# A change to a kernel

A Trainium2 kernel in raw Bass. Each change is traced through the code before it is run; then its result is given, and at the end why.

## The inputs

From the reference program:

~~~python
kernel_name = 'mk_prb_d2_jaxref_r8_09b2d6'
~~~

The reference program's inputs, by name, type and shape:

~~~text
L0_attn_x: float32 [8, 512, 128]
L0_attn_norm_w: float32 [128]
L0_attn_Wq: float32 [128, 128]
L0_attn_Wk: float32 [128, 128]
L0_attn_Wv: float32 [128, 128]
L0_attn_Wqf: float32 [8, 16]
L0_attn_Wkf: float32 [8, 16]
L0_attn_Wout: float32 [256, 128]
L0_ffn_w1_w: float32 [512, 128]
L0_ffn_w1_s: float32 [512]
L0_ffn_w2_w: float32 [512, 128]
L0_ffn_w2_s: float32 [512]
L0_ffn_h1_w: float32 [512, 512]
L0_ffn_h1_s: float32 [512]
L0_ffn_h2_w: float32 [512, 512]
L0_ffn_h2_s: float32 [512]
L0_ffn_w3_w: float32 [128, 512]
L0_ffn_w3_s: float32 [128]
L1_attn_Wq: float32 [128, 128]
L1_attn_bq: float32 [128]
L1_attn_Wk: float32 [128, 128]
L1_attn_bk: float32 [128]
L1_attn_Wv: float32 [128, 128]
L1_attn_bv: float32 [128]
L1_attn_Wo: float32 [128, 128]
L1_attn_bo: float32 [128]
L1_attn_ln_gamma: float32 [128]
L1_attn_ln_beta: float32 [128]
L1_ffn_Wg: float32 [8, 128]
L1_ffn_W1: float32 [8, 128, 512]
L1_ffn_b1: float32 [8, 512]
L1_ffn_W2: float32 [8, 512, 128]
L1_ffn_b2: float32 [8, 128]
~~~

## The kernel

This version passes the check below. Parts that the changes do not touch are left out, as marked.

~~~python
from contextlib import ExitStack
import math
import concourse.bass as bass
from concourse import mybir
F32 = mybir.dt.float32
F32R = mybir.dt.float32r
BF16 = mybir.dt.bfloat16
I32 = mybir.dt.int32
U32 = mybir.dt.uint32
ALU = mybir.AluOpType
ACT = mybir.ActivationFunctionType
AX_X = mybir.AxisListType.X
P = 128
NB, T = 8, 512
FIRST, LAST = 0, NB - 1
NT = T // P
H, D = 16, 8
G, HG = 4, 4
ROWS = 32
SG, SH = H // 2, 2
# ... lines 21 to 23 left out
SLOTS_Q, SLOTS_K = ((0, 3, 1), (3, 5, 1), (5, 6, 1)), ((1, 6, 2), (0, 5, 4), (2, 3, 1))
ONE_PAIR = 1.0 + 0x3F80 / 2 ** 23
FC = 4
E = 8
WIN = 64
WQ = P + WIN
LIN, CAUSAL, SLIDE = range(3)
# ... lines 31 to 40 left out
LOW = 2 * NT * WQ
SENT, FETCHED, PLACED = 3 * 16, SH * 16, 2 * SH * 16
# ... lines 43 to 52 left out
FULL = -(-((NB - 1) * T - E * (P - 1)) // P)
REST = TILES - FULL
# ... lines 55 to 83 stand in the diff
    units, a = [], 0
    def score(a):
        n = a % PAIRS
        if a < PAIRS:
            return [LIN_UNITS[n]] + ([f"rows{LIN}_{LIN_TURN[n]}"] if n in LIN_TURN else [])
        return ([CAUSAL_UNITS[n]] if before else []) + ([f"rows{LIN}_1"] if n == 15 else []) +\
            ([f"cols{LIN}"] if n == 21 else []) + ([f"rows{CAUSAL}_{CAUSAL_TURN[n]}"] if before and n in CAUSAL_TURN else []) +\
            (["slide_max"] if n == turned_at(before) else [])
    for d, (kind, n) in enumerate(maxima(before)):
# ... lines 93 to 96 left out
        units += [(SMAX_UNITS if kind == "smax" else CMAX_UNITS)[n]]
# ... lines 98 to 104 left out
def slide_order(before, this, after):
    units = []
    for n in range(len(SLIDE_UNITS)):
# ... lines 108 to 110 left out
        units += ["q1", "k1"] if n == 8 and after else []
        units += [f"rows{CAUSAL}_1"] if n == 10 and before else []
        units += ["qm1"] if n == 10 and after else []
        units += [f"cols{CAUSAL}"] if n == 13 and before else []
        units += [f"{which}{c}" for c in range(FC) for which in ("gate", "up")] if n == GATES_AT and after else []
# ... lines 116 to 134 stand in the diff
    return ROUTED + (AT_MAXIMA - ROUTED) * (n + 1) // PAIRS
LISTED, LISTED_REST = {3: 0, 7: 1, 10: 2}, {3: 0, 8: 1, 13: 2}
def tail_order():
    units = ["prefix"]
    def score(n):
        return [CAUSAL_UNITS[n]] + ([f"rows{CAUSAL}_{CAUSAL_TURN[n]}"] if n in CAUSAL_TURN else [])
    for n in range(PAIRS):
        units += [CMAX_UNITS[n]] + (["gatesT"] if n == 15 else []) + (["causal_max0"] if n == HALF else [])
    units += ["causal_max1"]
    for n in range(PAIRS):
        units += score(n)
    return units + [f"rows{CAUSAL}_1", f"cols{CAUSAL}", "mixed_causal"]
PARTS = {"opening": (False, False, True), "first": (False, True, True), "steady": (True, True, True), "last": (True, True, False),
         "tail": (True, False, False)}
TIMES = {"opening": 1, "first": 1, "steady": NB - 2, "last": 1, "tail": 1}
BANKS = 7
# ... lines 151 to 156 left out
def places_of(part, units):
    at, done, place, ring = 0, [0] * BANKS, {}, BANKS
    over = -len(units) % BANKS
    passed = {"hT1": over} if units[0] == "hT1" else dict.fromkeys(("h1_1", "h1_2", "h1_3", "h2_0", "h2_1", "h2_2")[:over], 1) if "h1_1" in units else {}
    for unit in units:
        if part == "tail" or (part, unit) == ("last", f"rows{SLIDE}_1"):
            ring = TAIL_BANKS
        at += passed.get(unit, 0)
        place[unit] = at % ring, done[at % ring]
        done[at % ring] += 1
# ... lines 167 to 172 stand in the diff
    done = 0
    for other in PARTS:
        if other == part:
            return done
        done += units_in(other, bank) * TIMES[other]
SHAPES = {
    "x": (NB, T, P), "wq": (P, P), "wqT": (P, P), "wk": (P, P), "wv": (P, P), "wqfT": (16, P), "wkfT": (16, P),
    "wout": (2, P, P), "norm_w": (P, 1),
    "w1T": (P, T), "w2T": (P, T), "h1T": (T, T), "h2T": (T, T), "w3T": (T, P),
    "s1": (P, FC), "s2": (P, FC), "sh1": (P, FC), "sh2": (P, FC), "s3": (P,),
# ... lines 183 to 188 left out
def build(nc, dram, out):
    with ExitStack() as ctx:
# ... lines 191 to 194 left out
        wq, wk, wv, wqm = (sb(n, [P, P]) for n in ("wq_s", "wk_s", "wv_s", "wqm_s"))
# ... lines 196 to 202 left out
        s1, s2, sh1, sh2 = (sb(n + "_s", [P, FC]) for n in ("s1", "s2", "sh1", "sh2"))
# ... lines 204 to 210 left out
        earlier = sb("earlier_s", [P, E * E])
# ... lines 212 to 249 left out
        hidden_c = [probs[:, 2 + c // 3, T * (c % 3):T * (c % 3 + 1)] for c in range(FC)]
        spare = sb("spare", [P, T // 2])
        masked = [x.bitcast(BF16)[:, T * n:T * (n + 1)]
# ... lines 253 to 261 left out
        wqT, blocks, bdm = (probs[:, 0, P * n:P * (n + 1)] for n in range(3))
        causal_f, slide_f = x1[:, 0, :], x1[:, 1:3, :].rearrange("p a n -> p (a n)")[:, 0:WQ]
        s3 = y[:, 0, :]
        wqfT, wkfT = (probs[0:16, 1, P * n:P * (n + 1)] for n in range(2))
        bank = [pb(f"bank{i}") for i in range(BANKS)]
# ... lines 267 to 295 left out
        S = {name: ctx.enter_context(nc.semaphore(name)) for name in counts}
        def due(name, sequence, count):
            (b, ahead), each = sequence, counts[name]
            return b * each + (ahead * each + count)
# ... lines 300 to 315 left out
        def bank_of(run, unit):
            return bank[PLACE[run[0]][unit][0]]
# ... lines 318 to 337 left out
        def slots_view(name, n):
            first, behind, step = (SLOTS_K if name in ("k1", "k2") else SLOTS_Q)[n]
            return by_slot(name)[:, first:behind:step, :]
        def slots_src(name, n):
            first, behind, step = (SLOTS_K if name in ("k1", "k2") else SLOTS_Q)[n]
            return parts_of[name][n].unsqueeze(1).to_broadcast([P, len(range(first, behind, step)), T])
        @block.sync
        def _(sp):
# ... lines 346 to 375 left out
            def send(sequence, name, n):
                sem = ("high", "mid", "low")[n]
                sp.wait_ge(S[f"{sem}_{name}"], due(f"{sem}_{name}", sequence, 1))
                sp.dma_start(slots_view(name, n), slots_src(name, n)).then_inc(S[f"sent_{name}"], 16)
# ... lines 380 to 389 left out
            def fetch_sent(sequence, name):
                sp.wait_ge(S[f"sent_{name}"], due(f"sent_{name}", sequence, SENT))
                fetch(name)
# ... lines 393 to 402 left out
            def store(run, result_of):
                sp.wait_ge(taken_sem(run, "mixed_causal"), taken_at(run, "mixed_causal"))
                sp.dma_start(out_v[result_of], y[:, :, :]).then_inc(S["stored"], 16)
# ... lines 406 to 410 left out
            def body(run, before, this, after):
# ... lines 412 to 416 left out
                if this:
                    place_max(run, "slide_max", mrow_s, Q1, "placed_s")
# ... lines 419 to 446 stand in the diff
                    if before:
                        sp.wait_ge(S["heads_out1"], due("heads_out1", (b, -1), G))
                    if after:
                        if part == "first":
                            sp.wait_ge(S["keys2_cleared"], 1)
                        sp.wait_ge(S["sent_k2"], due("sent_k2", (b, 0), SENT))
                        fetch("k2", LOWER)
                        fetch_sent((b, 0), "q2")
                        fetch("k2", UPPER, "upper")
                    else:
                        load_tiles(XB, XB + 2)
                        for name in ("k2", "q2"):
                            sp.wait_ge(S[f"sent_{name}"], due(f"sent_{name}", (b, 0), SENT))
                        for half, sem in ((LOWER, "slots"), (UPPER, "upper")):
                            fetch("k2", half, sem)
                            fetch("q2", half, sem)
# ... lines 463 to 488 left out
            def load_experts():
                done = ("steady", LAST - 1)
                sp.wait_ge(full_sem(done, "h1_3"), full_at(done, "h1_3"))
# ... lines 492 to 512 left out
        def _(pe):
# ... lines 514 to 538 left out
            def dense_low(run, unit, layer, c, terms=range(3 * FC)):
                w, w_low, x, x_low = layer
                to = bank_of(run, unit) if terms[0] else to_bank(run, unit)
# ... lines 542 to 546 left out
            def scores_into(run, unit, parts):
                to = to_bank(run, unit)
                for at, left, right in parts:
                    mm = pe.matmul(to[:, at:at + right.shape[1]], left, right, start=True, stop=True, skip_group_check=True)
                mm.then_inc(full_sem(run, unit), 1)
# ... lines 552 to 559 stand in the diff
            def causal_max(run, n):
                def part(h, j, at):
                    return at, q_part(Q2, h, P * j, P), K2b[:, h, 0:P * (j + 1)]
                p, u = n // 5, n % 5
                h = 2 * p + u // 2
                if u == 4:
                    parts = [part(2 * p, 1, 0), part(2 * p + 1, 1, 256)]
                else:
                    parts = [part(h, 2, 0), part(h, 0, 384)] if u % 2 else [part(h, 3, 0)]
                scores_into(run, CMAX_UNITS[n], parts)
            def tri_scores(run, units, keys, buf, n):
                def part(h, j, at):
                    return at, keys[:, h, P * j:P * (j + 1)], q_part(buf, h, P * j, TRI_N[j])
                p, u = n // 5, n % 5
                h = 2 * p + u // 2
                if u == 4:
                    parts = [part(2 * p, 2, 0), part(2 * p + 1, 2, 256)]
                else:
                    parts = [part(h, 1, 0), part(h, 3, 384)] if u % 2 else [part(h, 0, 0)]
                scores_into(run, units[n], parts)
            def slide_scores(run, n):
                h, parts = n // 2, []
# ... lines 582 to 584 left out
            def weigh(sequence, kind, g, other=None):
# ... lines 586 to 589 left out
                else:
                    pe.wait_ge(S[f"masked{kind}"], due(f"masked{kind}", sequence, 2 * g + 2))
                if g == 2:
                    pe.wait_ge(S[f"heads_copied{kind}"], due(f"heads_copied{kind}", sequence, 1))
                elif g == 0 and other:
                    pe.wait_ge(S[f"heads_copied{other[0]}"], due(f"heads_copied{other[0]}", other[1], G // 2))
# ... lines 596 to 615 left out
            def causal(run, sequence, n):
                if run[0] == "tail" and n == HALF:
                    pe.wait_ge(S["placed_last"], PLACED)
                elif n % HALF == 0:
                    pe.wait_ge(S["placed_c"], due("placed_c", sequence, PLACED * (n // HALF + 1)))
                tri_scores(run, CAUSAL_UNITS, K2b, Q2, n)
            def mix_causal(run):
                wait_taken(run, f"cols{CAUSAL}")
# ... lines 624 to 629 left out
            def mix_first(run):
                for kind in (LIN, SLIDE):
                    wait_taken(run, f"cols{kind}")
# ... lines 633 to 657 left out
            def pairs_stage(run, before):
# ... lines 659 to 666 left out
                def beside_causal(n):
# ... lines 668 to 679 left out
                    if n == turned_at(before):
                        turn_max(run, "slide_max", mx_s[:, :], SMAX_UNITS[-1])
                pe.wait_ge(S["slots_k1"], due("slots_k1", now, FETCHED))
                pe.wait_ge(S["upper_k1"], due("upper_k1", now, FETCHED))
                pe.wait_ge(S["slots_qm1"], due("slots_qm1", now, 16))
                a = 0
                for d, (kind, n) in enumerate(maxima(before)):
                    while a < scores_by(before, d):
                        linear(a) if a < PAIRS else beside_causal(a - PAIRS)
                        a += 1
                    if d == third_at(before):
# ... lines 691 to 698 stand in the diff
                    if (kind, n) == ("cmax", HALF):
                        pe.wait_ge(S["upper_k2"], due("upper_k2", previous, FETCHED))
                    slide_max(run, n) if kind == "smax" else causal_max(run, n)
# ... lines 702 to 707 left out
                while a < 2 * PAIRS:
                    beside_causal(a - PAIRS)
                    a += 1
            def slide_stage(run, before, this, after):
                _, b = run
                now, nxt, previous = (b, 0), (b, 1), (b, -1)
                if this:
                    pe.wait_ge(S["placed_s"], due("placed_s", now, PLACED))
                for n in range(len(SLIDE_UNITS)):
                    if this:
                        slide_scores(run, n)
                    if n == 4 and after:
                        pe.wait_ge(S["hrow1"], due("hrow1", nxt, 1))
                        turn(run, "hT1", lambda t: hrow[:, t, :])
                    if n == 7 and after:
                        pe.wait_ge(S["xn1"], due("xn1", nxt, 1))
# ... lines 724 to 732 left out
                    if n == 10 and after:
                        if not this:
                            pe.wait_ge(S["setup_done"], 1)
                        project(run, "qm1", wqm[:, :], hT[:, :])
                    if n in SLIDE_WEIGH and this:
                        weigh(now, SLIDE, SLIDE_WEIGH[n], (CAUSAL, previous) if before else (LIN, now))
# ... lines 739 to 746 left out
                            project(run, f"up{c}", w2T[:, c * P:(c + 1) * P], xnT[:, :])
                    if n == 18 and before:
# ... lines 749 to 754 stand in the diff
                    wait_taken(run, f"up{c}")
                whole = h1T_whole, h2T_whole
                dense(run, "h1_0", whole[0], hidden_a, 0)
                dense(run, "h1_1", whole[0], hidden_a, 1)
                project_rows(run, "v1", hT, wv[:, :])
                dense(run, "h1_2", whole[0], hidden_a, 2)
                dense(run, "h1_3", whole[0], hidden_a, 3)
                for c in range(FC):
                    wait_taken(run, f"h1_{c}")
# ... lines 764 to 769 stand in the diff
                layer1, layer2 = (h1T, low_h1, high_a, parts_a), (h2T, low_h2, high_b, parts_b)
                if after:
# ... lines 772 to 775 left out
                    project_rows(run, "v1", hT, wv[:, :])
                    pe.wait_ge(S["a_low"], due("a_low", now, FC))
                    dense_low(run, "h1_0", layer1, 0, range(2 * FC, 3 * FC))
# ... lines 779 to 801 stand in the diff
                    run_tiles(0, MIXED)
                pe.wait_ge(S["hrow2"], due("hrow2", now, 1))
# ... lines 804 to 809 stand in the diff
                if not after:
                    run_tiles(MIXED, QUERIED)
                pe.wait_ge(S["xn2"], due("xn2", now, 1))
                turn(run, "xnT2", lambda t: xn[:, t, :])
                project_rows(run, "v2", hT, wv1[:, :])
                if after:
                    dense_low(run, "h2_3", layer2, 3)
                wait_taken(run, "xnT2")
                project_rows(run, "logits", xnT, wgT[:, :], E)
                if not after:
                    run_tiles(QUERIED, ROUTED)
            def tail_stage(run):
# ... lines 822 to 824 left out
                for n in range(PAIRS):
                    if n == 0:
                        pe.wait_ge(S["slots_k2"], due("slots_k2", previous, FETCHED))
                        pe.wait_ge(S["slots_q2"], due("slots_q2", previous, 16))
                    if n == HALF:
                        pe.wait_ge(S["upper_k2"], due("upper_k2", previous, FETCHED))
# ... lines 831 to 875 left out
            def begin_tiles(run):
                for at in range(TAIL_BANKS, BANKS):
# ... lines 878 to 881 left out
            def run_tiles(first, behind):
                for i in range(first, behind):
                    if i + 2 < K2 * TILES:
                        tile_turn(i + 2)
                    if i + 1 < K2 * TILES:
# ... lines 887 to 895 stand in the diff
            pairs_stage(("first", FIRST), False)
# ... lines 897 to 909 left out
        def _(act):
# ... lines 911 to 918 left out
            def probs_from(run, unit, to, func, scale, bias, n=512):
                act.wait_ge(full_sem(run, unit), full_at(run, unit))
                bank = bank_of(run, unit)[:, 0:n]
                if len(to.shape) == 3:
                    bank = bank.rearrange("p (a n) -> p a n", a=2)
                return act.activation(to, bank, func, scale=scale, bias=bias).then_inc(taken_sem(run, unit), 1)
# ... lines 925 to 930 left out
            def tri_unit(run, units, slot, n, func, scale, bias):
                half, u = n % 5 // 2, n % 5
# ... lines 933 to 937 left out
            def copy_heads(sequence, kind, pair):
                act.wait_ge(S[f"heads_out{kind}"], due(f"heads_out{kind}", sequence, 2 * pair + 2))
                act.activation(ot[:, :], heads[:, :], ACT.Identity).then_inc(S[f"heads_copied{kind}"], 1)
            def gelu(run, unit, to, scale):
                evacuate(run, unit, to, ACT.Gelu, scale=scale).then_inc(taken_sem(run, unit), 1)
# ... lines 943 to 972 left out
            def slide_stage(run, before, this, after):
                _, b = run
                now, nxt, previous = (b, 0), (b, 1), (b, -1)
# ... lines 976 to 1001 left out
            def dense_stage(run, this, after):
                part, b = run
                now = (b, 0)
                if after:
# ... lines 1006 to 1010 left out
                    for c in range(FC):
# ... lines 1012 to 1022 stand in the diff
                    evacuate(run, "hT2", hT[:, :], ACT.Identity, scale=gamma[:, 0:1], bias=beta[:, 0:1]).then_inc(taken_sem(run, "hT2"), 1)
# ... lines 1024 to 1029 stand in the diff
                    act.wait_ge(S["high_q2"], due("high_q2", now, 1))
                    act.dma_start(slots_view("q2", 0), slots_src("q2", 0)).then_inc(S["sent_q2"], 16)
# ... lines 1032 to 1039 stand in the diff
                        run_tiles(MIXED, ROUTED)
                if after:
                    if not this:
                        gelu(run, "h2_2", hidden_c[2], sh2[:, 2:3])
                    gelu(run, "h2_3", hidden_c[3], sh2[:, 3:4])
# ... lines 1045 to 1085 left out
        def _(pool):
            def mask_tri(run, sequence, kind, units, p):
# ... lines 1088 to 1095 left out
                pool.affine_select(out=last, in_=last, compare_op=ALU.is_ge, fill=0.0, base=0,
                                   pattern=[[0, 2], [1, P]], channel_multiplier=-1).then_inc(S[f"masked{kind}"], 1)
# ... lines 1098 to 1143 left out
            def split_rest(sequence, names):
                for name in names:
                    pool.wait_ge(S[f"rest_{name}"], due(f"rest_{name}", sequence, 1))
                    pool.tensor_copy(parts_of[name][1], rest_of[name]).then_inc(S[f"mid_{name}"], 1)
                for name in names:
                    pool.wait_ge(S[f"mid_{name}"], due(f"mid_{name}", sequence, 1))
                    pool.tensor_tensor(parts_of[name][2], rest_of[name], parts_of[name][1], ALU.subtract).then_inc(S[f"low_{name}"], 1)
            def wait_whole(last):
                opening = ("opening", -1)
                pool.wait_ge(full_sem(opening, last), full_at(opening, last))
# ... lines 1154 to 1182 left out
            def body(run, before, this, after):
                _, b = run
                now, nxt, previous = (b, 0), (b, 1), (b, -1)
                for p in range(H // 2):
                    mask_tri(run, now, LIN, LIN_UNITS, p)
                    if before and p >= 2:
                        send_row(previous, p - 2)
# ... lines 1190 to 1196 stand in the diff
                        if p < 2:
                            send_row(previous, H // 2 - 2 + p)
                for p in range(H // 2):
# ... lines 1200 to 1207 stand in the diff
                    pool.wait_ge(S["stored"], due("stored", now, 0))
                pool.tensor_tensor(y[:, :, :], x1[:, :, :], bo1[:, :].unsqueeze(1).to_broadcast([P, NT, P]), ALU.add)\
# ... lines 1210 to 1257 left out
            pool.tensor_tensor(w3T[:, :, :], w3T[:, :, :], s3.unsqueeze(1).to_broadcast([P, FC, P]), ALU.mult).then_inc(S["w3_scaled"], 1)
            send_after()
            wait_whole("h1_3")
# ... lines 1261 to 1278 left out
        def _(dve):
# ... lines 1280 to 1298 left out
            def first_stats(sequence):
                dve.wait_ge(S["x_loaded"], due("x_loaded", sequence, 16))
                stats(sequence, 1, x_in, EPS_RMS)
            def take(run, unit, to, view=lambda x: x[:, :]):
                dve.wait_ge(full_sem(run, unit), full_at(run, unit))
                dve.tensor_copy(to, view(bank_of(run, unit))).then_inc(taken_sem(run, unit), 1)
            def split_rest(run, sequence, name, bias=None):
                high, rest = parts_of[name][0], rest_of[name]
                dve.wait_ge(S[f"high_{name}"], due(f"high_{name}", sequence, 1))
                if bias is None:
                    ins = dve.tensor_tensor(rest, bank_of(run, name)[:, :], high, ALU.subtract)
                else:
                    ins = dve.scalar_tensor_tensor(out=rest, in0=bank_of(run, name)[:, :], scalar=bias, in1=high, op0=ALU.add, op1=ALU.subtract)
                ins.then_inc(taken_sem(run, name), 1)
                dve.wait_ge(taken_sem(run, name), taken_at(run, name))
                dve.sem_inc(S[f"rest_{name}"], 1)
# ... lines 1315 to 1317 left out
            def take_v1(run):
                dve.wait_ge(full_sem(run, "v1"), full_at(run, "v1"))
                to, heads_in = V1.rearrange("p t a i c -> p (t a) i c"), bank_of(run, "v1")[:, :].rearrange("p (n b i d) -> p n b i d", b=2, i=HG, d=D)
                for b in range(2):
                    first = (D + 1) * (b + 1)
                    last = dve.tensor_copy(to[:, :, :, first:first + D], heads_in[:, :, b])
                last.then_inc(taken_sem(run, "v1"), 1)
            def take_v2(run):
                dve.wait_ge(full_sem(run, "v2"), full_at(run, "v2"))
                heads_in = bank_of(run, "v2")[:, :].rearrange("p (t g i d) -> p t g i d", t=NT, g=G, d=D)
                bias = bv1[:, :].rearrange("p (g i d) -> p g i d", g=G, d=D)
                for g in range(G):
                    first = (D + 1) * (g % 2 + 1)
# ... lines 1331 to 1349 stand in the diff
                def to_of(h, j):
# ... lines 1351 to 1355 left out
                if u == 4:
                    parts = [part(2 * p, 1, 0), part(2 * p + 1, 1, 256)]
                else:
                    parts = [part(h, 2, 0), part(h, 0, 384)] if u % 2 else [part(h, 3, 0)]
                row_max(run, CMAX_UNITS[n], parts)
            def negate_max(run, unit, mrow, sem, sequence, nth):
                dve.wait_ge(full_sem(run, unit), full_at(run, unit))
                top = bank_of(run, unit)[0:mrow.shape[0], 0:P]
                dve.tensor_scalar(mrow[:, 0, :], top, -1.0, None, ALU.mult).then_inc(S[sem], 1)
# ... lines 1365 to 1367 left out
            def copy_heads(sequence, kind, pair):
                dve.wait_ge(S[f"heads_out{kind}"], due(f"heads_out{kind}", sequence, 2 * pair + 2))
                dve.tensor_copy(ot[:, :], heads[:, :]).then_inc(S[f"heads_copied{kind}"], 1)
# ... lines 1371 to 1393 left out
            def shift_logits(run, now):
                dve.wait_ge(taken_sem(run, "logits"), taken_at(run, "logits"))
# ... lines 1396 to 1420 left out
            def weigh_experts(now):
# ... lines 1422 to 1426 left out
                dve.tensor_tensor(gates[:, :, :], exs[:, :, :], rsum[:, :].unsqueeze(2).to_broadcast([P, NT, E]), ALU.mult).then_inc(S["gated"], 1)
# ... lines 1428 to 1522 left out
            def gate(run, c, to):
                dve.wait_ge(taken_sem(run, f"gate{c}"), taken_at(run, f"gate{c}"))
                dve.wait_ge(full_sem(run, f"up{c}"), full_at(run, f"up{c}"))
                dve.scalar_tensor_tensor(out=to, in0=bank_of(run, f"up{c}")[:, :], scalar=s2[:, c:c + 1],
                                         in1=hidden_a[c], op0=ALU.mult, op1=ALU.mult).then_inc(taken_sem(run, f"up{c}"), 1)
# ... lines 1528 to 1530 left out
            def low_hidden(run, now, c):
                dve.wait_ge(S["b_high"], due("b_high", now, c + 1))
                dve.wait_ge(taken_sem(run, f"h1_{c}"), taken_at(run, f"h1_{c}"))
                dve.tensor_tensor(parts_b[c], whole_b[:, c, :], high_b[c].bitcast(F32), ALU.subtract).then_inc(S["b_low"], 1)
            def take_gates(run):
                take(run, "gatesT", gatesT[0:E, :], lambda x: x[0:E, :])
            def pairs_stage(run, before, after):
                _, b = run
                now, previous = (b, 0), (b, -1)
                def beside_scores(a):
                    n = a % PAIRS
                    if a in LIN_TURN:
                        divide_rows(run, now, LIN, LIN_TURN[a])
                    if a == PAIRS + 15:
# ... lines 1545 to 1547 left out
                    if a == PAIRS + 21:
                        take(run, f"cols{LIN}", attnT[:, LIN, :])
                    if a >= PAIRS and n in CAUSAL_TURN and before:
# ... lines 1551 to 1558 stand in the diff
                        beside_scores(a)
                        a += 1
                    if d == third_at(before):
# ... lines 1562 to 1564 left out
                        dve.tensor_tensor(xs[:, :, :], bank_of(run, "third_layer")[:, :].rearrange("p (t n) -> p t n", n=P), xa[:, :, :], ALU.add)\
                            .then_inc(taken_sem(run, "third_layer"), 1)
                    slide_max(run, n) if kind == "smax" else causal_max(run, n)
# ... lines 1568 to 1578 left out
            def slide_stage(run, before, this, after):
                _, b = run
                now, nxt, previous = (b, 0), (b, 1), (b, -1)
                if before and after:
                    normalize(nxt, 1, x_in)
                for n in range(len(SLIDE_UNITS)):
# ... lines 1585 to 1607 left out
                    if n == 26 and this:
                        divide_rows(run, now, SLIDE, 0)
# ... lines 1610 to 1615 left out
                if this:
                    mask_middle(run, H // 2 - 1)
            def dense_stage(run, this, after):
# ... lines 1619 to 1645 stand in the diff
                        for i in range(2):
# ... lines 1647 to 1652 stand in the diff
                    split_rest(run, now, "q2", bq1[:, 0:1])
                    split_low(now, "k2")
                    split_low(now, "q2")
                    if not after:
                        run_tiles(MIXED, QUERIED)
                    take(run, "xnT2", xnT[:, :])
                    take_v2(run)
                    take(run, "logits", lg[:, :, :], lambda x: x[:, 0:NT * E].rearrange("p (t e) -> p t e", e=E))
# ... lines 1661 to 1664 left out
            def tail_stage(run):
# ... lines 1666 to 1692 left out
                take(run, f"cols{CAUSAL}", attnT[:, CAUSAL, :])
# ... lines 1694 to 1696 left out
            def run_tiles(first, behind):
                for i in range(first + 2, min(behind + 2, K2 * TILES)):
                    stage_tile(i)
                    take_xT(i)
            first_stats((0, 0))
            dve.memset(heads[:, :], 0.0)
            dve.memset(mx_c[:, :], 0.0)
# ... lines 1704 to 1713 stand in the diff
            dve.wait_ge(S["gate_weights"], 16 * GATE_LOADS)
            dve.wait_ge(S["cleared"], 1)
            dve.tensor_copy(causal_neg[:, T - P:T], causal_f)
# ... lines 1717 to 1722 stand in the diff
            dense_stage(("first", FIRST), True, True)
            for b in range(1, LAST):
# ... lines 1725 to 1731 left out
def lay_out(i):
# ... lines 1733 to 1742 left out
    return {
        "x": c(i["L0_attn_x"]), "wq": c(i["L0_attn_Wq"]), "wqT": c(np.transpose(i["L0_attn_Wq"])), "wk": c(i["L0_attn_Wk"]),
        "wv": c(i["L0_attn_Wv"]), "wqfT": c(np.tile(np.transpose(i["L0_attn_Wqf"]), (1, H))),
        "wkfT": c(np.tile(np.transpose(i["L0_attn_Wkf"]), (1, H))), "wout": c(np.reshape(i["L0_attn_Wout"], (2, P, P))),
# ... lines 1747 to 1770 left out
~~~

## The check

Each version is built for the chip and then run in the instruction-level simulator with its race detector on. The run must end, and the outputs must be finite and agree with the reference within bounds. A version can fail by a data race, a semaphore race, a deadlock, NaN or inf, wrong values, a read of memory that it has not written, or a refusal by the build. The simulator fills memory that was never written with NaN and refuses most reads of bytes that still belong to an earlier tile.

## Change 1, to the kernel above

~~~diff
--- before.py
+++ after.py
@@ -55,29 +55,36 @@
 READY = K2 * FULL
 def tri_units(tag):
     return [f"{tag}{u}" for p in range(H // 2) for u in (f"{2 * p}a", f"{2 * p}b", f"{2 * p + 1}a", f"{2 * p + 1}b", f"_{p}")]
+def slide_unit(n):
+    return "ab"[n % 2], n // 2
 def slide_units(tag):
-    return [f"{tag}{h}{u}" for h in range(H) for u in "ab"]
+    return [tag + "{}{}".format(*slide_unit(n)) for n in range(2 * H)]
 GROUP = 10
 PAIRS = G * GROUP
 LIN_UNITS, CMAX_UNITS, CAUSAL_UNITS = tri_units("lin"), tri_units("cmax"), tri_units("causal")
 SMAX_UNITS, SLIDE_UNITS = slide_units("smax"), slide_units("slide")
 HALF = PAIRS // 2
-AHEAD, LEAD = 12, 8
+EARLY, AHEAD, LEAD = 10, 8, 10
 def maxima(before):
-    sliding = [("smax", n) for n in range(len(SMAX_UNITS))]
+    sliding = [("smax", n) for n in range(EARLY, len(SMAX_UNITS))]
     return sliding[:AHEAD] + [("cmax", n) for n in range(PAIRS)] + sliding[AHEAD:] if before else sliding
+SCORED = AHEAD + PAIRS + 10
 def scores_by(before, d):
     if not before:
-        return 8 + (PAIRS - 8) * d // (len(SMAX_UNITS) - 1)
-    return LEAD * d // AHEAD if d < AHEAD else LEAD + 61 * (d + 1 - AHEAD) // 60
+        return 8 + (PAIRS - 8) * d // (len(SMAX_UNITS) - EARLY - 1)
+    if d < AHEAD:
+        return LEAD * d // AHEAD
+    return min(LEAD + (PAIRS + HALF - LEAD) * (d - AHEAD) // (SCORED - AHEAD), 2 * PAIRS)
 def third_at(before):
-    return 8 if before else 0
+    return 4 if before else 0
 def turned_by(d):
     return {AHEAD + HALF + 2: 0, AHEAD + PAIRS + 2: 1}.get(d)
 LIN_WEIGH, LIN_TURN = {16: 0, 26: 1, 36: 2}, {33: 0}
 CAUSAL_WEIGH, CAUSAL_TURN = {16: 0, 26: 1, 36: 2}, {33: 0}
 GATES_AT = len(SLIDE_UNITS) // 2 - 1
 SLIDE_WEIGH, SLIDE_TURN = {12: 0, 20: 1}, {25: 0}
+def stats_at(before):
+    return 24 if before else 0
 def turned_at(before):
     return 31 if before else 0
 def pairs_order(before):
@@ -116,19 +123,28 @@
         units += ["mixed_causal"] if n == 18 and before else []
         units += [f"rows{SLIDE}_{SLIDE_TURN[n]}"] if n in SLIDE_TURN and this else []
     return units
+EARLY_AT = {"h1_1": (0, 0), "h1_2": (0, 2), "h1_3": (2, 4), "cols": (4, 6), "h2_0": (6, 8), "h2_1": (8, 10), "h2_2": (10, 10)}
 def dense_order(this, after):
+    def early(behind):
+        return [SMAX_UNITS[n] for n in range(*EARLY_AT[behind])] if after else []
     units = (["h1_0", "v1"] if this else ["h1_0"]) if after else []
-    units += (["h1_1", "h1_2"] if this else ["h1_1", "v1", "h1_2"]) if after else []
+    units += (["h1_1"] + early("h1_1") + ["h1_2"] + early("h1_2") if this else ["h1_1", "v1", "h1_2"]) if after else []
     units += [f"rows{SLIDE}_1"] if this else []
     units += ["h1_3"] if after else []
+    units += early("h1_3") if this else []
     units += [f"cols{SLIDE}"] if this else []
+    units += early("cols") if this else []
     units += ["h2_0"] if after else []
+    units += early("h2_0") if this else []
     units += ["mixed_first"] if this else []
     units += ["h2_1"] if after else []
+    units += early("h2_1") if this else []
     units += ["h2_2"] if after else []
-    units += ["hT2", "k2", "q2", "xnT2", "v2"] if this else []
+    units += ["hT2"] if this else []
+    units += early("h2_2") if this else []
+    units += ["k2", "q2", "xnT2", "v2"] if this else []
     units += ["h2_3"] if after else []
-    units += ["logits"] if this else []
+    units += ["logits"] if this else SMAX_UNITS[:EARLY] if after else []
     return units
 MIXED, QUERIED, ROUTED, AT_MAXIMA = 2, 3, 8, 37
 def tiles_by(n):
@@ -167,6 +183,7 @@
         at += 1
     return place
 PLACE = {part: places_of(part, units) for part, units in UNITS.items()}
+SETUP_BANK = PLACE["opening"]["gate0"][0]
 def units_in(part, bank):
     return sum(at == bank for at, _ in PLACE[part].values())
 def units_before(part, bank):
@@ -419,28 +436,27 @@
                 if after:
                     for name in ("q1", "k1", "qm1"):
                         send((b, 1), name, 0)
-                if before and this:
-                    store(run, b - 1)
                 if this and after:
                     load_x((b, 1), (b + 2) & (NB - 1))
                 if after:
-                    for n in (1, 2):
-                        for name in ("q1", "k1", "qm1"):
-                            send((b, 1), name, n)
+                    for name, n in (("q1", 1), ("k1", 1), ("q1", 2), ("k1", 2), ("qm1", 1), ("qm1", 2)):
+                        send((b, 1), name, n)
+                if before and this:
+                    store(run, b - 1)
                 if not after:
                     sp.wait_ge(S["lists_ready"], 1)
                     sp.wait_ge(S["rows_sent"], due("rows_sent", (b, 0), 0))
                     load_tiles(0, XB)
                 if after:
+                    sp.wait_ge(S["sent_k1"], due("sent_k1", (b, 1), SENT))
+                    fetch_sent((b, 1), "qm1")
                     if this:
                         sp.wait_ge(taken_sem(run, SLIDE_UNITS[-1]), taken_at(run, SLIDE_UNITS[-1]))
                     if part == "opening":
                         sp.wait_ge(S["keys1_cleared"], 2)
-                    sp.wait_ge(S["sent_k1"], due("sent_k1", (b, 1), SENT))
                     fetch("k1", LOWER)
-                    fetch_sent((b, 1), "qm1")
+                    fetch_sent((b, 1), "q1")
                     fetch("k1", UPPER, "upper")
-                    fetch_sent((b, 1), "q1")
                 if this:
                     for n in range(3):
                         send((b, 0), "k2", n)
@@ -552,8 +568,8 @@
             def q_part(buf, h, a, n):
                 return buf[:, h // SH, a:a + n]
             def slide_max(run, n):
-                h, parts = n // 2, []
-                for j in (2 * (n % 2), 2 * (n % 2) + 1):
+                (half, h), parts = slide_unit(n), []
+                for j in (0, 1) if half == "a" else (2, 3):
                     first = 0 if j == 0 else P * j - WIN
                     parts.append((WQ * (j % 2), q_part(Q1, h, P * j, P), K1[:, h, first:P * (j + 1)]))
                 scores_into(run, SMAX_UNITS[n], parts)
@@ -691,8 +707,6 @@
                         if not before:
                             pe.wait_ge(S["w3_scaled"], 1)
                         third_layer(run)
-                    if (kind, n) == ("smax", 0):
-                        pe.wait_ge(S["slots_q1"], due("slots_q1", now, 16))
                     if (kind, n) == ("cmax", 0):
                         pe.wait_ge(S["slots_k2"], due("slots_k2", previous, FETCHED))
                         pe.wait_ge(S["slots_q2"], due("slots_q2", previous, 16))
@@ -749,6 +763,9 @@
                         mix_causal(run)
                     if n in SLIDE_TURN and this:
                         turn_heads(run, now, SLIDE, SLIDE_TURN[n])
+            def wait_slide_slots(sequence):
+                pe.wait_ge(S["slots_k1"], due("slots_k1", sequence, FETCHED))
+                pe.wait_ge(S["slots_q1"], due("slots_q1", sequence, 16))
             def first_dense(run):
                 pe.wait_ge(S["h1_weights"], 16 * HIDDEN_LOADS)
                 for c in range(FC):
@@ -764,6 +781,14 @@
                 pe.wait_ge(S["h2_weights"], 16 * HIDDEN_LOADS)
                 for c in range(FC):
                     dense(run, f"h2_{c}", whole[1], hidden_b, c)
+                wait_slide_slots((run[1], 1))
+                for n in range(EARLY):
+                    slide_max(run, n)
+            def early(run, behind):
+                for n in range(*EARLY_AT[behind]):
+                    if n == 0:
+                        wait_slide_slots((run[1], 1))
+                    slide_max(run, n)
             def dense_stage(run, after):
                 part, b = run
                 now = (b, 0)
@@ -779,23 +804,29 @@
                 weigh(now, SLIDE, 2)
                 if after:
                     dense_low(run, "h1_1", layer1, 1)
+                    early(run, "h1_1")
                 weigh(now, SLIDE, 3)
                 if after:
                     dense_low(run, "h1_2", layer1, 2)
+                    early(run, "h1_2")
                 turn_heads(run, now, SLIDE, 1)
                 if after:
                     dense_low(run, "h1_3", layer1, 3)
+                    early(run, "h1_3")
                 turn_attn(run, SLIDE)
                 if after:
+                    early(run, "cols")
                     for c in range(FC):
                         pe.wait_ge(S["b_high"], due("b_high", now, c + 1))
                         dense_low(run, "h2_0", layer2, 0, range(c, c + 1))
                     dense_low(run, "h2_0", layer2, 0, range(FC, 2 * FC))
                     pe.wait_ge(S["b_low"], due("b_low", now, FC))
                     dense_low(run, "h2_0", layer2, 0, range(2 * FC, 3 * FC))
+                    early(run, "h2_0")
                 mix_first(run)
                 if after:
                     dense_low(run, "h2_1", layer2, 1)
+                    early(run, "h2_1")
                     dense_low(run, "h2_2", layer2, 2, range(9))
                 else:
                     begin_tiles(run)
@@ -804,6 +835,7 @@
                 turn(run, "hT2", lambda t: hrow[:, t, :])
                 if after:
                     dense_low(run, "h2_2", layer2, 2, range(9, 3 * FC))
+                    early(run, "h2_2")
                 wait_taken(run, "hT2")
                 project(run, "k2", wk1[:, :], hT[:, :])
                 project(run, "q2", wq1[:, :], hT[:, :])
@@ -887,9 +919,9 @@
                         tile_in(i + 1)
                     tile_back(i)
             pe.wait_ge(S["setup_weights"], 16 * SETUP_LOADS)
-            pe.matmul(bank[BANKS - 2][:, 0:P], wqfT, wkfT, start=True, stop=True).then_inc(S["setup_pe"], 1)
+            pe.matmul(bank[SETUP_BANK][:, 0:P], wqfT, wkfT, start=True, stop=True).then_inc(S["setup_pe"], 1)
             pe.wait_ge(S["setup_dve"], 1)
-            pe.matmul(bank[BANKS - 2][:, P:2 * P], wqT, bdm, start=True, stop=True).then_inc(S["setup_pe"], 1)
+            pe.matmul(bank[SETUP_BANK][:, P:2 * P], wqT, bdm, start=True, stop=True).then_inc(S["setup_pe"], 1)
             pe.wait_ge(S["first_weights"], 16 * FIRST_LOADS)
             slide_stage(("opening", -1), False, False, True)
             first_dense(("opening", -1))
@@ -1012,11 +1044,14 @@
                         if this:
                             evacuate(run, f"h1_{c}", high_b[c], ACT.Gelu, scale=sh1[:, c:c + 1]).then_inc(S["b_high"], 1)
                         gelu(run, f"h1_{c}", whole_b[:, c, :] if this else hidden_b[c], sh1[:, c:c + 1])
+                        if c == 1 and this:
+                            copy_heads(now, SLIDE, 1)
                     if this:
                         act.wait_ge(S["heads_out2"], due("heads_out2", now, G))
                     for c in range(2):
                         gelu(run, f"h2_{c}", hidden_c[c], sh2[:, c:c + 1])
                 if this and not after:
+                    copy_heads(now, SLIDE, 1)
                     tile_gelu(0)
                     run_tiles(0, MIXED)
                 if this:
@@ -1024,6 +1059,8 @@
                     if after:
                         act.wait_ge(S["sent_q1"], due("sent_q1", (b, 1), SENT))
                         act.wait_ge(S["sent_qm1"], due("sent_qm1", (b, 1), SENT))
+                    if after:
+                        gelu(run, "h2_2", hidden_c[2], sh2[:, 2:3])
                     split_high(run, now, "k2", bk1[:, 0:1])
                     split_high(run, now, "q2", bq1[:, 0:1])
                     split_mid(now, "k2")
@@ -1032,8 +1069,6 @@
                     split_mid(now, "q2")
                     act.wait_ge(S["mid_q2"], due("mid_q2", now, 1))
                     act.dma_start(slots_view("q2", 1), slots_src("q2", 1)).then_inc(S["sent_q2"], 16)
-                    if after:
-                        gelu(run, "h2_2", hidden_c[2], sh2[:, 2:3])
                     act.wait_ge(S["low_q2"], due("low_q2", now, 1))
                     act.dma_start(slots_view("q2", 2), slots_src("q2", 2)).then_inc(S["sent_q2"], 16)
                     if not after:
@@ -1190,7 +1225,7 @@
                     if not before:
                         beside_masks(p)
                 for p in range(H // 2):
-                    if p == 7 and after:
+                    if p == 6 and after:
                         power(nxt, 1)
                     if before:
                         mask_tri(run, previous, CAUSAL, CAUSAL_UNITS, p)
@@ -1200,8 +1235,10 @@
                     mask_slide(run, p)
                     if p == 1 and after:
                         add_input(nxt)
-                if after:
-                    split_rest(nxt, ("q1", "k1", "qm1"))
+                    if p == 3 and after:
+                        split_rest(nxt, ("q1", "k1"))
+                    if p == 4 and after:
+                        split_rest(nxt, ("qm1",))
                 power(now, 2)
                 pool.wait_ge(S["x1_ready"], due("x1_ready", now, 1))
                 if before:
@@ -1331,19 +1368,19 @@
                     last = dve.tensor_tensor(V2[:, :, g // 2, :, first:first + D], heads_in[:, :, g],
                                              bias[:, g].unsqueeze(1).to_broadcast([P, NT, HG, D]), ALU.add)
                 last.then_inc(taken_sem(run, "v2"), 1)
-            def row_max(run, unit, parts):
+            def row_max(run, unit, parts, in_place=False):
                 dve.wait_ge(full_sem(run, unit), full_at(run, unit))
-                beside = masked[PLACE[run[0]][unit][0]]
+                beside = bank_of(run, unit) if in_place else masked[PLACE[run[0]][unit][0]]
                 for to, at, mask in parts:
                     n = mask.shape[1]
                     last = dve.tensor_tensor_reduce(beside[:, at:at + n], bank_of(run, unit)[:, at:at + n], mask, 1.0, NEG, ALU.add, ALU.max, to)
                 last.then_inc(taken_sem(run, unit), 1)
             def slide_max(run, n):
-                h = n // 2
+                half, h = slide_unit(n)
                 def part(j, at):
                     to = (h % SH) * SG * NT + (h // SH) * NT + j
                     return mx_s[:, to:to + 1], at, slide_neg[:, WIN if j == 0 else 0:WQ]
-                row_max(run, SMAX_UNITS[n], [part(2, 0), part(3, WQ)] if n % 2 else [part(0, 0), part(1, WQ)])
+                row_max(run, SMAX_UNITS[n], [part(2, 0), part(3, WQ)] if half == "b" else [part(0, 0), part(1, WQ)], n < EARLY)
             def causal_max(run, n):
                 def part(h, j, at):
                     return to_of(h, j), at, causal_neg[:, T - P * (j + 1):T]
@@ -1551,8 +1588,8 @@
                         divide_rows(run, previous, CAUSAL, CAUSAL_TURN[n])
                     if a == PAIRS + turned_at(before):
                         negate_max(run, "slide_max", mrow_s, "negated_s", now, 1)
-                        if after:
-                            first_stats((b, 1))
+                    if a == PAIRS + stats_at(before) and after:
+                        first_stats((b, 1))
                 a = 0
                 for d, (kind, n) in enumerate(maxima(before)):
                     while a < scores_by(before, d):
@@ -1619,27 +1656,36 @@
                 _, b = run
                 now, nxt = (b, 0), (b, 1)
                 low = this and after
+                def early(behind):
+                    for n in range(*EARLY_AT[behind]):
+                        slide_max(run, n)
+                if after and not this:
+                    take_v1(run)
                 if this:
                     if low:
                         low_hidden(run, now, 0)
-                    copy_heads(now, SLIDE, 1)
-                if after:
-                    take_v1(run)
-                if this:
-                    if low:
                         low_hidden(run, now, 1)
+                        early("h1_1")
+                        dve.wait_ge(S["heads_out2"], due("heads_out2", now, G))
+                        take_v1(run)
+                        low_hidden(run, now, 2)
+                        early("h1_2")
                     divide_rows(run, now, SLIDE, 1)
                     if low:
-                        low_hidden(run, now, 2)
+                        early("h1_3")
+                        low_hidden(run, now, 3)
                     take(run, f"cols{SLIDE}", attnT[:, SLIDE, :])
                     if low:
-                        low_hidden(run, now, 3)
+                        early("cols")
+                        early("h2_0")
                     dve.wait_ge(full_sem(run, "mixed_first"), full_at(run, "mixed_first"))
                     dve.tensor_tensor(x1[:, :, :], bank_of(run, "mixed_first")[:, :].rearrange("p (t n) -> p t n", n=P), xs[:, :, :], ALU.add)\
                         .then_inc(taken_sem(run, "mixed_first"), 1)
                     dve.wait_ge(taken_sem(run, "mixed_first"), taken_at(run, "mixed_first"))
                     dve.sem_inc(S["x1_ready"], 1)
                     stats(now, 2, x1, EPS_LN)
+                    if low:
+                        early("h2_1")
                     if not after:
                         for i in range(2):
                             stage_tile(i)
@@ -1647,6 +1693,8 @@
                             take_xT(i)
                         run_tiles(0, MIXED - 1)
                     normalize(now, 2, x1)
+                    if low:
+                        early("h2_2")
                     if not after:
                         run_tiles(MIXED - 1, MIXED)
                     split_rest(run, now, "k2", bk1[:, 0:1])
@@ -1704,10 +1752,10 @@
             dve.memset(mx_s[:, :], 0.0)
             dve.wait_ge(S["setup_weights"], 16 * SETUP_LOADS)
             dve.wait_ge(S["setup_pe"], 1)
-            dve.tensor_tensor(bdm, bank[BANKS - 2][:, 0:P], blocks, ALU.mult).then_inc(S["setup_dve"], 1)
+            dve.tensor_tensor(bdm, bank[SETUP_BANK][:, 0:P], blocks, ALU.mult).then_inc(S["setup_dve"], 1)
             normalize((0, 0), 1, x_in)
             dve.wait_ge(S["setup_pe"], 2)
-            dve.tensor_copy(wqm[:, :], bank[BANKS - 2][:, P:2 * P]).then_inc(S["setup_done"], 1)
+            dve.tensor_copy(wqm[:, :], bank[SETUP_BANK][:, P:2 * P]).then_inc(S["setup_done"], 1)
             dve.memset(K1[:, 0:H // 2, :].bitcast(F32), 0.0).then_inc(S["keys1_cleared"], 1)
             slide_stage(("opening", -1), False, False, True)
             dense_stage(("opening", -1), False, True)
@@ -1717,6 +1765,8 @@
             dve.tensor_scalar(slide_top[:, :], slide_f[:, WIN:P], -1.0, HUGE, ALU.is_ge, ALU.mult)
             dve.tensor_copy(slide_neg[:, :], slide_f).then_inc(S["masks_ready"], 1)
             dve.wait_ge(S["masks_ready"], 1)
+            for n in range(EARLY):
+                slide_max(("opening", -1), n)
             dve.wait_ge(S["later_weights"], 16 * LATER_LOADS)
             pairs_stage(("first", FIRST), False, True)
             slide_stage(("first", FIRST), *PARTS["first"])
~~~

### Trace

**Step 1. Hunks in order.**
- Units: `slide_unit` orders the slide maxima as all sixteen "a" halves, then all "b" halves. `EARLY, AHEAD, LEAD = 10, 8, 10`; `maxima`, `scores_by`, `third_at` and `stats_at` follow.
- `dense_order`: ten smax units move into the dense part, or to the end of "opening". This touches the bank rotation.
- `SETUP_BANK`: the bank of the two setup products.
- SP: `store` moves behind the sends; the qm1 fetch goes earlier; q1 is fetched between k1 LOWER and k1 UPPER.
- PE: `slide_max` indices; the `slots_q1` wait leaves `pairs_stage`; `wait_slide_slots`, `early` and ten maxima in `first_dense` are new.
- ACT: `copy_heads(now, SLIDE, 1)` arrives; the h2_2 gelu moves up.
- Pool: `power` moves to p == 6; `split_rest` goes inside the slide loop at p 3 and 4.
- DVE: `row_max` gains `in_place`; statistics move; `dense_stage` is reordered; ten maxima follow `masks_ready` in the opening.

**Step 2. Are all 32 maxima still produced once, in the same order on PE and DVE?**
Units 0..9 are early. `maxima(True)` gives 10..17, then cmax 0..39, then 18..31. For the steady part `EARLY_AT` gives h1_2: 0,1; h1_3: 2,3; cols: 4,5; h2_0: 6,7; h2_1: 8,9; h1_1 and h2_2: none. `dense_order`, PE and DVE use the same table. PE places 8,9 after h2_1 and before h2_2, as the list does. Block LAST gets its early units from the steady body of block 6, and "last" has `after` False. The count is whole.

**Step 3. Is the in-place reduction legal?**
`beside = bank_of(run, unit) if in_place` makes VectorE write its PSUM input's own columns. The only PSUM tensor input is the score bank, and the mask is `slide_neg`. The Trainium skill allows one PSUM tensor input and 4-byte writes from VectorE; the accumulated score bank is read in 512-column views. Offsets are 0 and 192, widths 128 or 192, so the end is at most column 384. The write happens before `taken_sem` is incremented, so the next PE owner waits for it. Legal.

**Step 4. Does `SETUP_BANK` get overwritten early?**
The printed order puts q1, k1 and qm1 before gate0, and PE waits `setup_done` at n == 10 before qm1. gate0 comes at n == GATES_AT = 15. The units of the opening printed before it number fewer than seven, so none shares gate0's bank. Closed by `pe.wait_ge(S["setup_done"], 1)`.

**Step 5. Can the moved heads copy deadlock?**
ACT runs h1_0, h1_1, then copy pair 1, which waits `heads_out2` at 4. PE issues h1_1, weigh 2, weigh 3 and then h1_2, and weigh 3 needs neither h1_2 nor the second copy. `turn_heads` then has its copy. DVE waits for `heads_out2` at G = 4 before `take_v1`, which protects V1 from weigh's reads. That wait comes after `low_hidden` 0 and 1, whose gelus precede the ACT copy. No cycle is seen.

**Step 6. The qm1 fetch before the slide wait: can it overwrite qm1 while linear reads it?**
SP first waits `sent_k1` in full, which needs `low_k1` from Pool at p == 3 of the slide loop. By then Pool has executed `mask_tri(run, now, LIN, ...)` for all pairs, which follow the evacuation of the linear scores. That chain orders the fetch after those reads, as far as the printed lines show.

**Step 7. What do the early maxima read, and who has written it?**
`slide_max` on PE reads `q_part(Q1, h, ...)` and `K1[:, h, first:P * (j + 1)]`. With n < 16, `slide_unit(n)` is ("a", n), so h = n. The trips are:
- n = 0: head 0, K1[:, 0].
- n = 5: head 5, K1[:, 5].
- n = 8: head 8, K1[:, 8].
- n = 9: head 9, K1[:, 9].

The new guard waits `slots_k1` at FETCHED and `slots_q1` at 16, and nothing else. SP writes the keys in two halves: `fetch("k1", LOWER)`, then q1, then `fetch("k1", UPPER, "upper")`. The upper half therefore signals `upper_k1`, not `slots_k1`.

Which heads are UPPER? The definitions of `fetch`, LOWER and UPPER are left out. Printed lines still bear on the split: the causal maxima wait `upper_k2` at `("cmax", HALF)`, and the tail waits it at n == HALF = 20, where p = 20 // 5 = 4 and h = 2p = 8. The clear `K1[:, 0:H // 2, :]` also splits at head 8. The same `fetch` and the same constants serve k1 and k2. Heads 8 to 15 are the upper half.

**Step 8. Does anything else order heads 8 and 9 behind the upper fetch?**
In the version before, all maxima ran in `pairs_stage` after `pe.wait_ge(S["upper_k1"], due("upper_k1", now, FETCHED))`. That wait is still there, but the early units run before it.

In the opening, `first_dense` runs h2_0..h2_3, `wait_slide_slots((run[1], 1))`, then n = 0..9 without a further wait. Ring waits (`to_bank`) of units 8 and 9 concern DVE's release of banks, and DVE's chain there (`gate_weights`, `cleared`, `masks_ready`) shows no wait on `upper_k1`.

In a steady body, n = 8, 9 come after h2_1. The waits before them include `b_high`, `b_low`, bank releases, `mix_first` and `wait_slide_slots`; none comes from this body's upper K1 fetch.

Could `slots_q1` imply it? The q1 fetch is issued before the upper one, so its completion says nothing about a later DMA. The skill also states that DMAs on one queue are not ordered by completion; only the full semaphore count shows landed data. The question stays open in the code: no line closes it.

**Step 9. Remaining places.**
The overwrite side of K1 is held by `taken_sem(run, SLIDE_UNITS[-1])`. `store` after the sends still precedes Pool's `stored` wait, and the sends need Pool only up to p == 4. The h2_2 gelu before `split_high` k2 matches PE, which finishes h2_2 before k2. `mx_s` is rewritten for the next block only after its transposes in the pairs stage. Nothing further is found.

**Step 10. Weighing.**
The fault met first is in the opening: the matmuls of units 8 and 9 read K1 heads 8 and 9 while the upper-half DMA writes them, with no wait on `upper_k1`. It recurs in "first" and every steady body. Actual values may come out right if the DMA lands early, but the access pair is unordered on every schedule, so the race detector is expected to report it. The residual doubt is the unseen definition of LOWER and UPPER. The forecast is a data race on K1.

Verdict before the run: it fails with a data race (chance of passing: 13 in 100).

### Result

The version passed the check. It also gave the right result on a Trainium2 chip.

## Why change 1 passed

A near version failed with a data race:

~~~text
PsumBankConflict: PSUM bank conflict (core 0): PE WRITE(bank5) and the earlier DVE READ(bank5) both use PSUM bank 5, partitions 0-31, and nothing orders them: the earlier instruction is DVE instruction #23 and engine PE is only synchronized with DVE instructions through #22.
Prior Instruction I-16180 : DVE TensorCopy wait:S[setup_pe]>=2 out=[dt.float32@wqm_s_set:[[128, 128], [1, 128]]] in=[dt.float32@bank5_set+128:[[512, 128], [1, 128]]]  update:S[setup_done]++1
[cut]
~~~

From that version to this one:

~~~diff
--- before.py
+++ after.py
@@ -84,5 +84,6 @@
 GATES_AT = len(SLIDE_UNITS) // 2 - 1
 SLIDE_WEIGH, SLIDE_TURN = {12: 0, 20: 1}, {25: 0}
-STATS_AT = 24
+def stats_at(before):
+    return 24 if before else 0
 def turned_at(before):
     return 31 if before else 0
@@ -183,4 +184,5 @@
     return place
 PLACE = {part: places_of(part, units) for part, units in UNITS.items()}
+SETUP_BANK = PLACE["opening"]["gate0"][0]
 def units_in(part, bank):
     return sum(at == bank for at, _ in PLACE[part].values())
@@ -918,7 +920,7 @@
                     tile_back(i)
             pe.wait_ge(S["setup_weights"], 16 * SETUP_LOADS)
-            pe.matmul(bank[BANKS - 2][:, 0:P], wqfT, wkfT, start=True, stop=True).then_inc(S["setup_pe"], 1)
+            pe.matmul(bank[SETUP_BANK][:, 0:P], wqfT, wkfT, start=True, stop=True).then_inc(S["setup_pe"], 1)
             pe.wait_ge(S["setup_dve"], 1)
-            pe.matmul(bank[BANKS - 2][:, P:2 * P], wqT, bdm, start=True, stop=True).then_inc(S["setup_pe"], 1)
+            pe.matmul(bank[SETUP_BANK][:, P:2 * P], wqT, bdm, start=True, stop=True).then_inc(S["setup_pe"], 1)
             pe.wait_ge(S["first_weights"], 16 * FIRST_LOADS)
             slide_stage(("opening", -1), False, False, True)
@@ -1587,5 +1589,5 @@
                     if a == PAIRS + turned_at(before):
                         negate_max(run, "slide_max", mrow_s, "negated_s", now, 1)
-                    if a == PAIRS + STATS_AT and after:
+                    if a == PAIRS + stats_at(before) and after:
                         first_stats((b, 1))
                 a = 0
@@ -1751,8 +1753,8 @@
             dve.wait_ge(S["setup_weights"], 16 * SETUP_LOADS)
             dve.wait_ge(S["setup_pe"], 1)
-            dve.tensor_tensor(bdm, bank[BANKS - 2][:, 0:P], blocks, ALU.mult).then_inc(S["setup_dve"], 1)
+            dve.tensor_tensor(bdm, bank[SETUP_BANK][:, 0:P], blocks, ALU.mult).then_inc(S["setup_dve"], 1)
             normalize((0, 0), 1, x_in)
             dve.wait_ge(S["setup_pe"], 2)
-            dve.tensor_copy(wqm[:, :], bank[BANKS - 2][:, P:2 * P]).then_inc(S["setup_done"], 1)
+            dve.tensor_copy(wqm[:, :], bank[SETUP_BANK][:, P:2 * P]).then_inc(S["setup_done"], 1)
             dve.memset(K1[:, 0:H // 2, :].bitcast(F32), 0.0).then_inc(S["keys1_cleared"], 1)
             slide_stage(("opening", -1), False, False, True)
~~~

`EARLY` units are safe because of how `slide_unit` numbers them: it returns `"ab"[n % 2], n // 2`. `range(EARLY)` therefore covers both halves of heads 0 to 4. Those keys lie below the split that `K1[:, 0:H // 2, :]` and `("cmax", HALF)` place at head 8. `wait_slide_slots` waits `slots_k1` at `FETCHED` and `slots_q1`. Head 8 is first read at n = 16, in `pairs_stage`, after the retained `upper_k1` wait.

The near version shows the other weak place. Ten maxima lengthen the opening, and `over = -len(units) % BANKS` moves every opening unit to another bank. The setup products stayed in `BANKS - 2`, bank 5. The message names the DVE `TensorCopy` into `wqm_s` and a later PE write to bank 5 that nothing orders behind that copy, DVE #23. The writing unit is not named; likely it is one issued before the `setup_done` wait, such as q1.

`SETUP_BANK = PLACE["opening"]["gate0"][0]` ties the scratch bank to the rotation. gate0 is issued at n == 15, after the n == 10 wait on `setup_done`, and too few units precede it to reuse its bank. The deciding rule, in the message and the PSUM page, is that two engines must be ordered on one bank and partition quadrant.

The trace in hindsight. The forecast was wrong. Step 7 is the false one that decided it, following step 1: it read the order as all sixteen "a" halves first and set `slide_unit(n)` to ("a", n). The printed code is `return "ab"[n % 2], n // 2`, so n = 8 is ("a", 4) and n = 9 is ("b", 4). Only the text of the unit name changed, to half before head; the order of heads did not. Running the function for n = 1, which gives ("b", 0), would have shown it.

The split at head 8 in step 7 was right, and so was the remark in step 8 that `slots_q1` implies nothing about the upper fetch. Neither matters, since heads 8 and 9 are not read early. The race claimed in steps 8 and 10 falls with it. Step 4 reached the hazard that the near version met and closed it with the right wait, but did not say that the added units shift the banks, which is why the bank had to change. Two slips changed no conclusion: step 5 puts h1_1 before weigh 2, while the printed order on PE is weigh 2, h1_1, weigh 3, h1_2; and step 3 speaks of 512-column views, while `row_max` in place reads slices of 128 or 192 columns.

To carry over. When units move ahead of a wait, evaluate the index function for several n before naming the slices they read. When units are added to a rotation of PSUM banks, recheck every use of a fixed bank number beside it.
